# A change to a kernel

A Trainium2 kernel in Tile for eight cores. Each change is traced through the code before it is run; then its result is given, and at the end why.

## The inputs

From the reference program:

~~~python
kernel_name = 'mk_flamingo_gated_d1_seqx_r4_e62d9c'
~~~

The reference program's inputs, by name, type and shape, before any split over the cores:

~~~text
x: bfloat16 [32, 128, 256]
ctx_1024: bfloat16 [32, 128, 256]
g_xattn: bfloat16 [1]
g_ffn: bfloat16 [1]
L0_xattn_Wt: bfloat16 [128, 128]
L0_xattn_Wp: bfloat16 [128, 128]
L0_xattn_Wg: bfloat16 [128, 128]
L0_xattn_Wz: bfloat16 [8, 16, 16]
L0_xattn_gamma: bfloat16 [128]
L0_xattn_beta: bfloat16 [128]
L0_ffn_Wq: bfloat16 [512, 256]
L0_ffn_keys: bfloat16 [4, 128, 2, 64]
L0_ffn_down_embed: bfloat16 [4096, 256]
L0_ffn_up_embed: bfloat16 [4096, 256]
L0_ffn_Wg: bfloat16 [1024, 256]
L0_ffn_Wu: bfloat16 [1024, 256]
L0_ffn_Wd: bfloat16 [256, 1024]
~~~

## The kernel

This version passes the check below.

~~~python
import concourse.bass as bass
from concourse import mybir
BF = mybir.dt.bfloat16
F32 = mybir.dt.float32
U32 = mybir.dt.uint32
U16 = mybir.dt.uint16
ALU = mybir.AluOpType
AF = mybir.ActivationFunctionType
AX = mybir.AxisListType
PSUM = bass.MemoryType.PSUM
P = 128
NB = 4
D = 256
NIX = 32
EPS = 1e-5
def input_shard_spec():
    s = (("core_a", "core_b", "hbm"), None, None)
    return {"x": s, "ctx_1024": s}
def kernel(tc, ins, outs):
    nc = tc.nc
    out = outs[0]
    V, S, T, G = nc.vector, nc.scalar, nc.tensor, nc.gpsimd
    RG = [list(range(8))]
    ET = mybir.EngineType
    with tc.tile_pool(name="const", bufs=1) as cp, tc.tile_pool(name="work", bufs=2) as wp:
        xr = ins["x"].rearrange("b c d -> c b d")
        cr = ins["ctx_1024"].rearrange("b c d -> c b d")
        xt = [cp.tile([P, 2, D], BF, name="xt%d" % i) for i in range(2)]
        ct = [cp.tile([P, 2, D], BF, name="ct%d" % i) for i in range(2)]
        wx = cp.tile([P, 3, P], BF, name="wx")
        wz = cp.tile([P, 16], BF, name="wz")
        gam = cp.tile([P, 4], BF, name="gam")
        nc.sync.dma_start(out=xt[0][:], in_=xr[:, 0:2])
        S.dma_start(out=wz[:], in_=ins["L0_xattn_Wz"].rearrange("g o c -> (g o) c"))
        nc.sync.dma_start(out=ct[0][:], in_=cr[:, 0:2])
        S.dma_start(out=wx[:, 0, :], in_=ins["L0_xattn_Wt"][:, :])
        nc.sync.dma_start(out=wx[:, 1, :], in_=ins["L0_xattn_Wp"][:, :])
        S.dma_start(out=wx[:, 2, :], in_=ins["L0_xattn_Wg"][:, :])
        nc.sync.dma_start(out=xt[1][:], in_=xr[:, 2:4])
        nc.sync.dma_start(out=ct[1][:], in_=cr[:, 2:4])
        keysT = cp.tile([P, 512], BF, name="keysT")
        wq = cp.tile([P, 4, D], BF, name="wq")
        for p in range(2):
            nc.sync.dma_start(
                out=wq[p * 64:(p + 1) * 64],
                in_=ins["L0_ffn_Wq"][p * 256:(p + 1) * 256, :].rearrange("(h n) d -> n h d", h=4),
            )
        nc.sync.dma_start_transpose(out=keysT[:], in_=ins["L0_ffn_keys"].rearrange("h k p n -> (h k) (p n)"))
        dnT = [cp.tile([P, 2, 2048], BF, name="dnT%d" % q) for q in range(2)]
        for q in range(2):
            nc.sync.dma_start_transpose(out=dnT[q][:], in_=ins["L0_ffn_down_embed"][q * 2048:(q + 1) * 2048, :])
        wgfT = cp.tile([P, 2, 1024], BF, name="wgfT")
        wufT = cp.tile([P, 2, 1024], BF, name="wufT")
        nc.sync.dma_start_transpose(out=wgfT[:], in_=ins["L0_ffn_Wg"][:, :])
        nc.sync.dma_start_transpose(out=wufT[:], in_=ins["L0_ffn_Wu"][:, :])
        wdT = cp.tile([P, 8, D], BF, name="wdT")
        nc.sync.dma_start_transpose(out=wdT[:], in_=ins["L0_ffn_Wd"][:, :])
        up = cp.tile([P, NIX, D], BF, name="up")
        nc.sync.dma_start(out=up[:], in_=ins["L0_ffn_up_embed"].rearrange("(a p) d -> p a d", p=P))
        mhalf = cp.tile([P, 8], F32, name="mhalf")
        G.memset(mhalf[:], -0.5)
        ones = cp.tile([P, P], BF, name="ones")
        G.memset(ones[:], 1.0)
        spun = cp.tile([P, 256], BF, name="spun")
        V.memset(spun[:], 0.0)
        warm = cp.tile([P, 2], F32, name="warm")
        S.activation(warm[:, 0:1], mhalf[:, 0:1], AF.Silu)
        ident = cp.tile([P, P], BF, name="ident")
        G.affine_select(out=ident[:], in_=ones[:], pattern=[[-1, P]], compare_op=ALU.is_equal, fill=0.0,
                        base=0, channel_multiplier=1)
        gm = cp.tile([P, 8, 16], BF, name="gm")
        G.affine_select(out=gm[:], in_=ones[:].rearrange("p (a b) -> p a b", b=16), pattern=[[-16, 8], [0, 16]],
                        compare_op=ALU.is_ge, fill=0.0, base=0, channel_multiplier=1)
        G.affine_select(out=gm[:], in_=gm[:], pattern=[[16, 8], [0, 16]],
                        compare_op=ALU.is_ge, fill=0.0, base=15, channel_multiplier=-1)
        for c, n in ((2, "g_xattn"), (3, "g_ffn")):
            G.dma_start(out=gam[:, c:c + 1], in_=ins[n].rearrange("(o c) -> o c", o=1).to_broadcast([P, 1]))
        for c, n in ((0, "gamma"), (1, "beta")):
            G.dma_start(out=gam[:, c:c + 1], in_=ins["L0_xattn_" + n].rearrange("(c o) -> c o", o=1))
        gm16 = cp.tile([P, P], F32, name="gm16")
        gth = cp.tile([P, 2], F32, name="gth")
        tgg = cp.tile([P, 2], F32, name="tgg")
        hnc = [cp.tile([P, D], F32, name="hnc%d" % b) for b in range(NB)]
        hnT = [cp.tile([P, 2, 2 * P], BF, name="hnT%d" % i) for i in range(2)]
        AT = cp.tile([P, 2, 1024], BF, name="AT")
        sil = [cp.tile([P, NIX, 2 * P], BF, name="sil%d" % i) for i in range(2)]
        aT = [cp.tile([P, 8, 2 * P], BF, name="aT%d" % i) for i in range(2)]
        mine = [cp.tile([P, D], BF, name="mine%d" % b) for b in range(3)]
        every = [cp.tile([P, 8, D], BF, name="every%d" % b) for b in range(NB)]
        last_m = [cp.tile([P, P], BF, name="last_m%d" % c) for c in range(2)]
        with tc.tile_pool(name="psm", bufs=3, space=PSUM) as pm:
            pw_cm = tc.tile_pool(name="ps1", bufs=1, space=PSUM)
            ps = pw_cm.__enter__()
            wxT = cp.tile([P, 2, P], BF, name="wxT")
            w2T = cp.tile([P, P], BF, name="w2T")
            def fold_pg():
                ptr = pm.tile([P, 2, P], BF, name="mm")
                for i in range(2):
                    T.transpose(ptr[:, i, :], wx[:, 1 + i, :], ident[:])
                S.activation(wxT[:], ptr[:], AF.Copy)
            wzbT = cp.tile([P, P], BF, name="wzbT")
            def fold_z():
                wzbd = cp.tile([P, 8, 16], BF, name="wzbd")
                V.tensor_tensor(out=wzbd[:], in0=gm[:], in1=wz[:].unsqueeze(1).to_broadcast([P, 8, 16]), op=ALU.mult)
                ptr2 = pm.tile([P, P], BF, name="mm")
                T.transpose(ptr2[:], wzbd[:].rearrange("p a b -> p (a b)"), ident[:])
                S.activation(wzbT[:], ptr2[:], AF.Copy)
            def fold_t():
                pw2 = pm.tile([P, P], F32, name="mm")
                T.matmul(pw2[:], lhsT=wx[:, 0, :], rhs=wzbT[:], start=True, stop=True)
                S.activation(w2T[:], pw2[:], AF.Copy)
            class Pair:
                def __init__(self, hf):
                    self.hf, self.x2, self.c2 = hf, xt[hf], ct[hf]
                def new(self, shape, name, dt=F32):
                    t = cp.tile(shape, dt, name="%s_%d" % (name, self.hf))
                    setattr(self, name, t)
                    return t
                def rsqrt(self, name, var):
                    ve = self.new([P, 2], "ve" + name)
                    V.tensor_scalar(ve[:], var, EPS, None, op0=ALU.add)
                    G.tensor_tensor(out=self.new([P, 2], name)[:], in0=ve[:], in1=mhalf[:, :2], op=ALU.pow)
                def x_stats(self):
                    st, mv = self.new([P, 2, 6], "st"), self.new([P, 2, 2], "mv")
                    for i in range(2):
                        V.bn_stats(st[:, i, :], self.x2[:, i, :])
                    for i in range(2):
                        V.bn_aggr(mv[:, i, :], st[:, i, :])
                    self.rsqrt("rs", mv[:, :, 1])
                def x_shift(self):
                    V.scalar_tensor_tensor(out=self.new([P, 2], "nb")[:], in0=self.mv[:, :, 0], scalar=-1.0, in1=self.rs[:],
                                           op0=ALU.mult, op1=ALU.mult)
                def x_norm(self, i):
                    if i == 0:
                        self.new([P, 2, D], "xn", BF)
                    S.activation(self.xn[:, i, :], self.x2[:, i, :], AF.Identity, bias=self.nb[:, i:i + 1], scale=self.rs[:, i:i + 1])
                def p_mm(self):
                    self.pp = ps.tile([P, 2, D], F32, name="pp")
                    T.matmul(self.pp[:], lhsT=wxT[:, 0, :], rhs=self.xn[:], start=True, stop=True)
                def g_mm0(self):
                    self.pg = ps.tile([P, 2, D], F32, name="pg")
                    T.matmul(self.pg[:], lhsT=wxT[:, 1, :], rhs=self.c2[:], start=True, stop=True)
                def g_mm1(self):
                    S.activation(self.new([P, 2, D], "gsb")[:], self.pg[:], AF.Copy)
                def y_mm(self):
                    self.py = ps.tile([P, 2, D], F32, name="py%d" % self.hf)
                    T.matmul(self.py[:], lhsT=w2T[:], rhs=self.c2[:], start=True, stop=True)
                def zt_(self):
                    zt = self.new([P, 2, D], "z")
                    S.activation(zt[:], self.c2[:], AF.Copy, scale=gth[:, 0:1])
                def z_(self):
                    G.tensor_tensor(out=self.z[:], in0=self.z[:], in1=self.x2[:], op=ALU.add)
                def y_stats(self):
                    sp = self.new([P, 2, 3], "sp")
                    sty, mvy = self.new([P, 2, 6], "sty"), self.new([P, 2, 2], "mvy")
                    for i in range(2):
                        V.bn_stats(sty[:, i, :], self.py[:, i, :])
                    for i in range(2):
                        V.bn_aggr(mvy[:, i, :], sty[:, i, :])
                def y_sums(self):
                    sp, mvy = self.sp, self.mvy
                    V.tensor_copy(sp[:, :, 1], mvy[:, :, 0])
                    V.tensor_tensor(out=sp[:, :, 2], in0=mvy[:, :, 0], in1=mvy[:, :, 0], op=ALU.mult)
                    V.tensor_tensor(out=sp[:, :, 2], in0=sp[:, :, 2], in1=mvy[:, :, 1], op=ALU.add)
                def att(self):
                    sp = self.sp
                    for i in range(2):
                        jk = wp.tile([P, D], BF, name="jk")
                        V.scalar_tensor_tensor(out=jk[:], in0=self.pp[:, i, :], scalar=2.0, in1=self.gsb[:, i, :],
                                               op0=ALU.mult, op1=ALU.mult, accum_out=sp[:, i, 0:1])
                def sums(self):
                    self.pgs = pm.tile([P, 2, 3], F32, name="mm")
                    T.matmul(self.pgs[:], lhsT=gm16[:], rhs=self.sp[:], start=True, stop=True)
                def a_var(self):
                    gs, t1, t2 = self.new([P, 2, 3], "gs"), self.new([P, 2], "t1"), self.new([P, 2], "t2")
                    V.tensor_copy(gs[:], self.pgs[:])
                    V.tensor_tensor(out=t1[:], in0=gs[:, :, 1], in1=gs[:, :, 1], op=ALU.mult)
                    V.tensor_tensor(out=t2[:], in0=gs[:, :, 0], in1=gs[:, :, 0], op=ALU.mult)
                    V.tensor_tensor(out=t1[:], in0=gs[:, :, 2], in1=t1[:], op=ALU.subtract)
                    V.tensor_tensor(out=t2[:], in0=t1[:], in1=t2[:], op=ALU.mult)
                    self.rsqrt("rv", t2[:])
                def h_(self):
                    sc = self.new([P, 2], "sc")
                    V.scalar_tensor_tensor(out=sc[:], in0=self.gs[:, :, 0], scalar=tgg[:, 0:1], in1=self.rv[:], op0=ALU.mult, op1=ALU.mult)
                    sth, mvh = self.new([P, 2, 6], "sth"), self.new([P, 2, 2], "mvh")
                    for i in range(2):
                        b = 2 * self.hf + i
                        V.scalar_tensor_tensor(out=hnc[b][:], in0=self.py[:, i, :], scalar=sc[:, i:i + 1], in1=self.z[:, i, :],
                                               op0=ALU.mult, op1=ALU.add)
                    for i in range(2):
                        V.bn_stats(sth[:, i, :], hnc[2 * self.hf + i][:])
                    for i in range(2):
                        V.bn_aggr(mvh[:, i, :], sth[:, i, :])
                    self.rsqrt("rs2", mvh[:, :, 1])
                    cb = self.new([P, 2], "cb")
                    V.tensor_tensor(out=cb[:], in0=sc[:], in1=self.gs[:, :, 1], op=ALU.mult)
                    V.tensor_scalar(cb[:], cb[:], -1.0, tgg[:, 1:2], op0=ALU.mult, op1=ALU.add)
                def h_norm(self):
                    nb2 = self.new([P, 2], "nb2")
                    V.scalar_tensor_tensor(out=nb2[:], in0=self.mvh[:, :, 0], scalar=-1.0, in1=self.rs2[:], op0=ALU.mult, op1=ALU.mult)
                    hns = []
                    for i in range(2):
                        hn = wp.tile([P, D], BF, name="hn")
                        S.activation(hn[:], hnc[2 * self.hf + i][:], AF.Identity, bias=nb2[:, i:i + 1], scale=self.rs2[:, i:i + 1])
                        hns.append(hn)
                    for i in range(2):
                        hn = hns[i]
                        pt = pm.tile([P, 2, P], BF, name="mm")
                        for k in range(2):
                            T.transpose(pt[:, k, :], hn[:, k * P:(k + 1) * P], ident[:])
                        S.activation(hnT[self.hf][:, :, i * P:(i + 1) * P], pt[:], AF.Copy)
                def h_shift(self):
                    for i in range(2):
                        b = 2 * self.hf + i
                        G.tensor_scalar(hnc[b][:], hnc[b][:], self.cb[:, i:i + 1], None, op0=ALU.add)
            def fold_keys():
                for dc in range(2):
                    for p in range(2):
                        pa = pm.tile([P, 512], F32, name="mm")
                        for h in range(4):
                            T.matmul(pa[:, h * P:(h + 1) * P], lhsT=wq[p * 64:(p + 1) * 64, h, dc * P:(dc + 1) * P],
                                     rhs=keysT[p * 64:(p + 1) * 64, h * P:(h + 1) * P], start=True, stop=True)
                        S.activation(AT[:, dc, p * 512:(p + 1) * 512], pa[:], AF.Copy)
            sims = {}
            def score(b):
                if b == 0:
                    halves = [ps.tile([P, 512], F32, name=n) for n in ("pg", "pp")]
                    keep = [h[:].rearrange("p (h k) -> p h k", k=P) for h in halves]
                else:
                    sim = cp.tile([P, 8, P], F32, name="sim%d" % b)
                    keep = [sim[:, 0:4, :], sim[:, 4:8, :]]
                for hf in range(2):
                    pS = halves[hf] if b == 0 else pm.tile([P, 512], F32, name="mm")
                    for k in range(2):
                        T.matmul(pS[:], lhsT=hnT[b // 2][:, k, (b % 2) * P:(b % 2 + 1) * P],
                                 rhs=AT[:, k, hf * 512:(hf + 1) * 512], start=(k == 0), stop=(k == 1))
                    if b:
                        S.activation(keep[hf], pS[:], AF.Copy)
                sims[b] = keep
            def down(pr, u0, u1):
                for u in range(u0, u1):
                    pw = pm.tile([P, 2, 256], F32, name="mm")
                    for i in range(2):
                        ix = 2 * u + i
                        for k in range(2):
                            T.matmul(pw[:, i], lhsT=dnT[ix // 16][:, k, (ix % 16) * P:(ix % 16 + 1) * P], rhs=hnT[pr][:, k, :],
                                     start=(k == 0), stop=(k == 1))
                    S.activation(sil[pr][:, 2 * u:2 * u + 2, :], pw[:], AF.Silu)
            def mlp(pr, u0, u1):
                for u in range(u0, u1):
                    ev = []
                    for w, f, n in ((wgfT, AF.Silu, "sg"), (wufT, AF.Copy, "su")):
                        pw = pm.tile([P, 2, 256], F32, name="mm")
                        for i in range(2):
                            c = 2 * u + i
                            for k in range(2):
                                T.matmul(pw[:, i], lhsT=w[:, k, c * P:(c + 1) * P], rhs=hnT[pr][:, k, :],
                                         start=(k == 0), stop=(k == 1))
                        e = wp.tile([P, 2, 256], BF, name=n, bufs=4)
                        S.activation(e[:], pw[:], f)
                        ev.append(e)
                    gated.append((pr, u, ev))
            gated = []
            def gate(n, E):
                for pr, u, ev in gated[:n]:
                    E.tensor_tensor(out=aT[pr][:, 2 * u:2 * u + 2, :], in0=ev[0][:], in1=ev[1][:], op=ALU.mult)
                del gated[:n]
            iota = cp.tile([P, P], BF, name="iota")
            iota8 = cp.tile([P, 8, 8, 8], BF, name="iota8")
            st_ = {}
            def pick_a(b):
                sim = sims.pop(b)
                m8 = wp.tile([P, 8, 8], F32, name="m8")
                mi = wp.tile([P, 8, 8], U32, name="mi")
                for i in range(9):
                    if i < 8:
                        V.max(out=m8[:, i, :], in_=sim[i // 4][:, i % 4, :])
                        yield
                    if i > 0:
                        V.max_index(out=mi[:, i - 1, :], in_max=m8[:, i - 1, :], in_values=sim[(i - 1) // 4][:, (i - 1) % 4, :])
                        yield
                cand = wp.tile([P, 4, 8, 8], F32, name="cand")
                V.tensor_tensor(out=cand[:], in0=m8[:, 0:4, :].unsqueeze(3).to_broadcast([P, 4, 8, 8]),
                                in1=m8[:, 4:8, :].unsqueeze(2).to_broadcast([P, 4, 8, 8]), op=ALU.add)
                yield
                mib = wp.tile([P, 8, 8], BF, name="mib")
                V.tensor_copy(mib[:], mi[:])
                yield
                s8 = wp.tile([P, 4, 8], F32, name="s8")
                pk = wp.tile([P, 4, 8], U16, name="pk")
                for h in range(5):
                    if h < 4:
                        V.max(out=s8[:, h, :], in_=cand[:, h].rearrange("p a b -> p (a b)"))
                        yield
                    if h > 0:
                        V.max_index(out=pk[:, h - 1, :], in_max=s8[:, h - 1, :], in_values=cand[:, h - 1].rearrange("p a b -> p (a b)"))
                        yield
                dd = wp.tile([P, 4, 8], F32, name="dd")
                V.tensor_tensor(out=dd[:], in0=s8[:], in1=s8[:, :, 0:1].to_broadcast([P, 4, 8]), op=ALU.subtract)
                yield
                ab = wp.tile([P, 2, 32, 2], U16, name="ab")
                pk2 = pk[:].rearrange("p h k -> p (h k)").unsqueeze(2).to_broadcast([P, 32, 2])
                V.tensor_scalar(ab[:, 0], pk2, 3, None, op0=ALU.logical_shift_right)
                yield
                V.tensor_scalar(ab[:, 1], pk2, 7, None, op0=ALU.bitwise_and)
                yield
                eq = wp.tile([P, 8, 8, 8], BF, name="eq")
                st_[b] = (dd, eq, mib, ab)
                V.tensor_tensor(out=eq[:].rearrange("p s k (a t) -> p (s k) a t", t=2),
                                in0=iota8[:].rearrange("p s k (a t) -> p (s k) a t", t=2),
                                in1=ab[:].rearrange("p s k t -> p (s k) t").unsqueeze(2).to_broadcast([P, 64, 4, 2]), op=ALU.is_equal)
                yield
            def pick_t(b):
                th = wp.tile([P, 4, 8], F32, name="th")
                S.activation(th[:], st_[b][0][:], AF.Tanh, scale=0.5)
                st_[b] += (th,)
            hot = {}
            def pick_b(b):
                dd, eq, mib, ab, th = st_.pop(b)
                V.tensor_tensor(out=eq[:], in0=eq[:], in1=mib[:].unsqueeze(2).to_broadcast([P, 8, 8, 8]), op=ALU.mult)
                yield
                idx = wp.tile([P, 8, 8], BF, name="idx")
                with nc.allow_low_precision("sum of one nonzero small integer"):
                    V.tensor_reduce(out=idx[:], in_=eq[:], axis=AX.X, op=ALU.add)
                yield
                dn = wp.tile([P, 4, 8], F32, name="dn")
                V.tensor_scalar(dn[:], th[:], -1.0, 1.0, op0=ALU.mult, op1=ALU.add)
                yield
                cl = wp.tile([P, 4, 8], BF, name="cl")
                V.tensor_scalar(cl[:], idx[:, 0:4], 31.5, 127.0, op0=ALU.is_ge, op1=ALU.mult)
                yield
                V.reciprocal(dn[:], dn[:])
                yield
                pack = wp.tile([P, 3, 4, 8], BF, name="pack")
                V.tensor_scalar(pack[:, 0], idx[:, 0:4], 31.0, None, op0=ALU.min)
                yield
                ee = wp.tile([P, 4, 8], F32, name="ee")
                V.scalar_tensor_tensor(out=ee[:], in0=th[:], scalar=1.0, in1=dn[:], op0=ALU.add, op1=ALU.mult)
                yield
                V.tensor_tensor(out=pack[:, 1], in0=idx[:, 4:8], in1=cl[:], op=ALU.max)
                yield
                zs = wp.tile([P, 4], F32, name="zs")
                V.tensor_reduce(out=zs[:], in_=ee[:], axis=AX.X, op=ALU.add)
                yield
                V.reciprocal(zs[:], zs[:])
                yield
                V.tensor_tensor(out=pack[:, 2], in0=ee[:], in1=zs[:].unsqueeze(2).to_broadcast([P, 4, 8]), op=ALU.mult)
                yield
                pT = wp.tile([P, 3, 32], BF, name="pT")
                V.transpose(out=pT[:].rearrange("p a b -> p (a b)"), in_=pack[:].rearrange("p a b c -> p (a b c)"))
                yield
                T2 = wp.tile([P, 3, 32, 2], BF, name="T2")
                V.tensor_copy(T2[:], pT[:].unsqueeze(3).to_broadcast([P, 3, 32, 2]))
                yield
                oA = wp.tile([P, 32, 32], BF, name="oA")
                oB = wp.tile([P, 32, P], BF, name="oB")
                hot[b] = (oA, oB)
                def pairs(ap):
                    return ap.rearrange("p g (a t) -> p g a t", t=2)
                def iot(n):
                    return iota[:, 0:n].rearrange("p (a t) -> p a t", t=2).unsqueeze(1).to_broadcast([P, 32, n // 2, 2])
                def row(r, n):
                    return T2[:, r].unsqueeze(2).to_broadcast([P, 32, n // 2, 2])
                V.tensor_tensor(out=pairs(oA[:]), in0=iot(32), in1=row(0, 32), op=ALU.is_equal)
                yield
                E = G if b < 3 else V
                E.tensor_tensor(out=pairs(oA[:]), in0=pairs(oA[:]), in1=row(2, 32), op=ALU.mult)
                V.tensor_tensor(out=pairs(oB[:]), in0=iot(P), in1=row(1, P), op=ALU.is_equal)
                yield
            def steps(gen, n=99):
                for _ in range(n):
                    if next(gen, 0) == 0:
                        return
            def zipped(u, v):
                live = [u, v]
                while live:
                    for g in list(live):
                        if next(g, 0) == 0:
                            live.remove(g)
            def spin(n):
                junk = ps.tile([P, 256], F32, name="junk")
                for _ in range(n):
                    T.matmul(junk[:], lhsT=ident[:], rhs=spun[:], start=True, stop=True)
            H0, H1 = Pair(0), Pair(1)
            with tc.manual_schedule(engines={ET.PE, ET.Activation, ET.DVE, ET.Pool}):
                H0.x_stats()
                spin(8)
                fold_pg()
                fold_z()
                V.tensor_scalar(gm16[:], gm[:].rearrange("p a b -> p (a b)"), 1.0 / 16.0, None, op0=ALU.mult)
                H0.x_shift()
                H1.x_stats()
                H0.g_mm0()
                H0.x_norm(0)
                fold_t()
                spin(2)
                H0.y_mm()
                H0.x_norm(1)
                H0.p_mm()
                H0.y_stats()
                H0.y_sums()
                H0.g_mm1()
                H1.x_shift()
                S.activation(gth[:], gam[:, 2:4], AF.Tanh)
                spin(11)
                H0.att()
                H0.sums()
                H0.zt_()
                H0.z_()
                V.tensor_scalar(tgg[:], gam[:, 0:2], gth[:, 0:1], None, op0=ALU.mult)
                H1.g_mm0()
                H1.y_mm()
                H1.g_mm1()
                spin(6)
                H1.x_norm(0)
                H1.x_norm(1)
                H1.p_mm()
                H0.a_var()
                H1.zt_()
                fold_keys()
                spin(12)
                H1.y_stats()
                H1.z_()
                H0.h_()
                H1.y_sums()
                H1.att()
                H1.sums()
                H0.h_norm()
                H1.a_var()
                score(0)
                score(1)
                a0 = pick_a(0)
                down(0, 0, 4)
                H1.h_()
                steps(a0, 5)
                H1.h_norm()
                G.iota(iota8[:], pattern=[[0, 8], [0, 8], [1, 8]], base=0, channel_multiplier=0, allow_small_or_imprecise_dtypes=True)
                G.iota(iota[:], pattern=[[1, P]], base=0, channel_multiplier=0, allow_small_or_imprecise_dtypes=True)
                H0.h_shift()
                H1.h_shift()
                for e in every:
                    G.tensor_copy(e[:, 0, 0:1], hnc[3][:, 0:1])
                steps(a0)
            pw_cm.__exit__(None, None, None)
            with tc.tile_pool(name="psG", bufs=1, space=PSUM) as pG, tc.tile_pool(name="pso", bufs=1, space=PSUM) as pso, \
                    tc.collective(replica_groups=RG, shared_outs=[e[:] for e in every], sems=5) as cc:
                gXs = {}
                def spread(b, q):
                    oA, oB = hot[b]
                    if q == 0:
                        gXs[b] = wp.tile([P, NIX, P], BF, name="gX")
                    gX = gXs[b]
                    pg4 = pG.tile([P, 4, 16, 32], F32, name="pg4")
                    for g in range(16):
                        for j in range(4):
                            T.matmul(pg4[:, j, g, :], lhsT=oB[32 * j:32 * j + 32, 16 * q + g, :],
                                     rhs=oA[32 * j:32 * j + 32, 16 * q + g, :], start=True, stop=True,
                                     tile_position=(32 * j, 0))
                    for j in range(4):
                        t0 = 32 * j + 16 * q
                        S.activation(gX[:, :, t0:t0 + 16].rearrange("p x g -> p g x"), pg4[:, j], AF.Copy)
                def weigh(b, E, c0=0, c1=4):
                    gX = gXs[b]
                    for c in range(c0, c1):
                        cs = slice(8 * c, 8 * c + 8)
                        E.tensor_tensor(out=gX[:, cs, :], in0=gX[:, cs, :], in1=sil[b // 2][:, cs, (b % 2) * P:(b % 2 + 1) * P],
                                        op=ALU.mult)
                def send(src, dst, sem):
                    inc = cc.remote_dma_broadcast_einops(dst, src, remote_sem=sem, repeat="R p f -> S p R f")
                    cc.wait_inc(sem, inc, acquire=[dst])
                def store(b):
                    nc.sync.dma_start(out=out.rearrange("(r b) c d -> b c r d", r=8)[b], in_=every[b][:])
                pos = {}
                def fin_mm(b, lo, hi):
                    if lo == 0:
                        pos[b] = pm.tile([P, D], F32, name="mm") if b == 1 else pso.tile([P, D], F32, name="po")
                    ts = slice((b % 2) * P, (b % 2 + 1) * P)
                    for n in range(lo, hi):
                        l, r = (aT[b // 2][:, n, ts], wdT[:, n, :]) if n < 8 else (gXs[b][:, n - 8, :], up[:, n - 8, :])
                        T.matmul(pos[b][:], lhsT=l, rhs=r, start=(n == 0), stop=(n == 39))
                def fin_out(b):
                    V.scalar_tensor_tensor(out=mine[b][:], in0=pos[b][:], scalar=gth[:, 1:2], in1=hnc[b][:],
                                           op0=ALU.mult, op1=ALU.add)
                    send(mine[b][:], every[b][:], cc.sems[b])
                    store(b)
                def spread_last(b, q):
                    oA, oB = hot[b]
                    if q == 0:
                        gXs[b] = wp.tile([P, NIX, P], BF, name="gX")
                    gX = gXs[b]
                    xs = slice(16 * q, 16 * q + 16)
                    t0 = (b % 2) * P
                    pg4 = pG.tile([P, 4, 32, 16], F32, name="pg4")
                    for g in range(32):
                        for j in range(4):
                            T.matmul(pg4[:, j, g, :], lhsT=oB[32 * j:32 * j + 32, g, :], rhs=oA[32 * j:32 * j + 32, g, xs],
                                     start=True, stop=True, tile_position=(32 * j, 0))
                    wt = sil[b // 2][:, :, t0:t0 + P]
                    xa, xv = slice(16 * q, 16 * q + 8), slice(16 * q + 8, 16 * q + 16)
                    g4 = pg4[:].rearrange("p j g x -> p (j g) x")
                    S.activation(gX[:, xa, :].rearrange("p x t -> p t x"), g4[:, :, 0:8], AF.Copy)
                    V.tensor_tensor(out=gX[:, xv, :].rearrange("p x t -> p t x"), in0=g4[:, :, 8:16],
                                    in1=wt[:, xv, :].rearrange("p x t -> p t x"), op=ALU.mult)
                    V.tensor_tensor(out=gX[:, xa, :], in0=gX[:, xa, :], in1=wt[:, xa, :], op=ALU.mult)
                dcs = [slice(c * P, (c + 1) * P) for c in range(2)]
                def fin_last_mlp(b):
                    pos[b] = [pm.tile([P, P], F32, name="mm") for _ in range(2)]
                    for c in range(2):
                        for i in range(8):
                            T.matmul(pos[b][c][:], lhsT=aT[b // 2][:, i, (b % 2) * P:(b % 2 + 1) * P], rhs=wdT[:, i, dcs[c]],
                                     start=(i == 0), stop=False)
                def fin_last_up(b, x0, x1, c):
                    for ix in range(x0, x1):
                        T.matmul(pos[b][c][:], lhsT=gXs[b][:, ix, :], rhs=up[:, ix, dcs[c]], start=False, stop=(ix == NIX - 1))
                def fin_last_out(b):
                    for c in range(2):
                        V.scalar_tensor_tensor(out=last_m[c][:], in0=pos[b][c][:], scalar=gth[:, 1:2], in1=hnc[b][:, dcs[c]],
                                               op0=ALU.mult, op1=ALU.add)
                        send(last_m[c][:], every[b][:, :, dcs[c]], cc.sems[3 + c])
                    store(b)
                with tc.manual_schedule(engines={ET.PE, ET.Activation, ET.DVE, ET.Pool}):
                    down(0, 4, 8)
                    pick_t(0)
                    down(0, 8, 16)
                    score(2)
                    score(3)
                    zipped(pick_b(0), pick_a(1))
                    mlp(0, 0, 4)
                    gate(4, G)
                    pick_t(1)
                    spread(0, 0)
                    down(1, 0, 2)
                    spread(0, 1)
                    weigh(0, G, 0, 2)
                    down(1, 2, 10)
                    zipped(pick_b(1), pick_a(2))
                    weigh(0, G, 2, 4)
                    pick_t(2)
                    spread(1, 0)
                    down(1, 10, 12)
                    spread(1, 1)
                    weigh(1, G, 0, 2)
                    down(1, 12, 16)
                    mlp(1, 0, 4)
                    fin_mm(0, 0, 24)
                    zipped(pick_b(2), pick_a(3))
                    weigh(1, G, 2, 4)
                    pick_t(3)
                    spread(2, 0)
                    fin_mm(0, 24, 40)
                    spread(2, 1)
                    weigh(2, G, 2, 4)
                    fin_mm(1, 0, 40)
                    b3 = pick_b(3)
                    steps(b3, 1)
                    gate(1, V)
                    gate(1, V)
                    steps(b3, 3)
                    gate(1, V)
                    steps(b3, 3)
                    gate(1, V)
                    steps(b3, 3)
                    fin_out(0)
                    steps(b3, 1)
                    weigh(2, V, 0, 1)
                    steps(b3, 1)
                    weigh(2, V, 1, 2)
                    steps(b3, 2)
                    fin_out(1)
                    steps(b3)
                    fin_mm(2, 0, 32)
                    spread_last(3, 0)
                    fin_mm(2, 32, 40)
                    fin_last_mlp(3)
                    spread_last(3, 1)
                    fin_out(2)
                    fin_last_up(3, 0, 16, 0)
                    fin_last_up(3, 0, 16, 1)
                    fin_last_up(3, 16, 32, 0)
                    fin_last_up(3, 16, 32, 1)
                    fin_last_out(3)
~~~

## The check

Each version is built for the chip and then run in the instruction-level simulator with its race detector on. The run must end, and the outputs must be finite and agree with the reference within bounds. A version can fail by a data race, a semaphore race, a deadlock, NaN or inf, wrong values, a read of memory that it has not written, or a refusal by the build. The simulator fills memory that was never written with NaN and refuses most reads of bytes that still belong to an earlier tile. Tile gives a tile its slot at its first write; tiles of one tag take their slots in the order in which the code first writes them, while other ready work may be reordered; a deadlock over slots is found when the kernel is built. The race detector takes semaphore waits and drains, with what follows from them, as order. Queue order serves between TensorE's matmuls and transposes, except in the row-tile case below; on another engine it does not order a compute instruction's write after an earlier compute instruction's read, whatever the distance. It also counts as data races, when nothing orders them, two engines on one PSUM bank and 32-partition quadrant, reads included; two matmuls from different row tiles of one tiling mode into one bank and quadrant; and two Pool instructions in which different Q7 cores both read or both write the same 16 partitions, the cores being counted from each operand's start partition. A wait on an engine's compute instruction covers its earlier compute instructions. Most reads of SBUF or PSUM bytes last written under another tensor's name are refused, padding included.

## Change 1, to the kernel above

~~~diff
--- before.py
+++ after.py
@@ -363,7 +363,7 @@
                     return T2[:, r].unsqueeze(2).to_broadcast([P, 32, n // 2, 2])
                 V.tensor_tensor(out=pairs(oA[:]), in0=iot(32), in1=row(0, 32), op=ALU.is_equal)
                 yield
-                E = G if b < 3 else V
+                E = G if b == 0 else V
                 E.tensor_tensor(out=pairs(oA[:]), in0=pairs(oA[:]), in1=row(2, 32), op=ALU.mult)
                 V.tensor_tensor(out=pairs(oB[:]), in0=iot(P), in1=row(1, P), op=ALU.is_equal)
                 yield
@@ -532,25 +532,25 @@
                     down(1, 0, 2)
                     spread(0, 1)
                     weigh(0, G, 0, 2)
-                    down(1, 2, 10)
+                    down(1, 2, 9)
                     zipped(pick_b(1), pick_a(2))
                     weigh(0, G, 2, 4)
                     pick_t(2)
                     spread(1, 0)
-                    down(1, 10, 12)
+                    down(1, 9, 12)
                     spread(1, 1)
                     weigh(1, G, 0, 2)
                     down(1, 12, 16)
                     mlp(1, 0, 4)
-                    fin_mm(0, 0, 24)
                     zipped(pick_b(2), pick_a(3))
                     weigh(1, G, 2, 4)
+                    spread(2, 0)
                     pick_t(3)
-                    spread(2, 0)
-                    fin_mm(0, 24, 40)
+                    fin_mm(0, 0, 16)
                     spread(2, 1)
+                    fin_mm(0, 16, 40)
                     weigh(2, G, 2, 4)
-                    fin_mm(1, 0, 40)
+                    fin_mm(1, 0, 36)
                     b3 = pick_b(3)
                     steps(b3, 1)
                     gate(1, V)
@@ -559,23 +559,22 @@
                     gate(1, V)
                     steps(b3, 3)
                     gate(1, V)
-                    steps(b3, 3)
-                    fin_out(0)
-                    steps(b3, 1)
+                    steps(b3, 4)
                     weigh(2, V, 0, 1)
                     steps(b3, 1)
                     weigh(2, V, 1, 2)
-                    steps(b3, 2)
+                    steps(b3)
+                    fin_out(0)
+                    spread_last(3, 0)
+                    fin_mm(1, 36, 40)
                     fin_out(1)
-                    steps(b3)
-                    fin_mm(2, 0, 32)
-                    spread_last(3, 0)
-                    fin_mm(2, 32, 40)
+                    fin_mm(2, 0, 24)
+                    spread_last(3, 1)
+                    fin_mm(2, 24, 40)
                     fin_last_mlp(3)
-                    spread_last(3, 1)
-                    fin_out(2)
                     fin_last_up(3, 0, 16, 0)
                     fin_last_up(3, 0, 16, 1)
                     fin_last_up(3, 16, 32, 0)
+                    fin_out(2)
                     fin_last_up(3, 16, 32, 1)
                     fin_last_out(3)
~~~

### Trace

1. The diff, hunk by hunk.
 - `E = G if b == 0 else V`: the in-place multiply of `oA` for b = 1 and 2 moves from Pool to VectorE. Tile `oA`, tag "oA", 2 slots.
 - `down(1, 2, 9)` and `down(1, 9, 12)`: the split point of u moves from 10 to 9. Tags "mm"; buffer `sil[1]`.
 - `fin_mm(0, 0, 24)` leaves its place before `zipped(pick_b(2), pick_a(3))`. `spread(2, 0)` goes ahead of `pick_t(3)`, and the batch-0 sum becomes `fin_mm(0, 0, 16)`, `spread(2, 1)`, `fin_mm(0, 16, 40)`. Tags "gX" (2 slots), "pg4" (1), "po" (1).
 - `fin_mm(1, 0, 36)` leaves n = 36..39 for later. Tag "mm".
 - The tail: `fin_out(0)` after `steps(b3)`; `spread_last(3, 0)` before `fin_mm(1, 36, 40)`; `fin_mm(2, 0, 24)`, `spread_last(3, 1)`, `fin_mm(2, 24, 40)`; `fin_out(2)` between the last up-projections. Tags "gX", "pg4", "po", "mm"; semaphores `cc.sems[0..4]`.

2. The engine of the `oA` multiply. The VectorE form is already executed for b = 3 with identical shapes [128, 32, 16, 2], bf16, both operands in SBUF starting at partition 0, so the operand is legal for that engine. The reader is `spread`, `rhs=oA[...]`, traced after `pick_b` has ended for b = 1 and 2, so the dependency on the writer is recorded whichever engine writes. Closed.

3. The `down` split. Pair 1 still gets u = 0..1, 2..8, 9..11, 12..15, that is 16 units, each writing `sil[1][:, 2u:2u+2]`. All 32 columns are written before `weigh(2, G, 2, 4)`. "mm" tiles are evacuated within each unit by a ScalarE activation. Closed.

4. The batch-0 sum and batch-2 spread. First the slots. `gXs[b] = wp.tile([P, NIX, P], BF, name="gX")` comes from `wp`, `bufs=2`, without an override. First writes occur in order b = 0, 1, 2, 3. gX0 takes one slot at `spread(0, 0)`, gX1 the other at `spread(1, 0)`. gX2 is first written by the ScalarE copies of `spread(2, 0)`: `S.activation(gX[:, :, t0:t0 + 16]..., pg4[:, j], AF.Copy)`. At that point a slot is needed from gX0 or gX1.
 Readers of gX0: `weigh(0, ...)` on Pool and `fin_mm(0, ...)` for n = 8..39, `gXs[b][:, n - 8, :]`, on TensorE. Readers of gX1 include `fin_mm(1, ...)`, which comes later still. So the copies of `spread(2, 0)` cannot start until n = 39 of `fin_mm(0, ...)` has read gX0.

5. Question: does TensorE reach n = 39 without needing those copies? `pg4 = pG.tile([P, 4, 16, 32], F32, name="pg4")` is 4·16·32·4 = 8192 bytes per partition, four PSUM banks, and `pG` has `bufs=1`. The Trainium skill's PSUM page gives 8 banks; pm takes 3, pso 1 and pG 4, so no second pg4 exists.
 TensorE order in the old code: `fin_mm(0, 0, 24)`, matmuls of `spread(2, 0)`, `fin_mm(0, 24, 40)`, matmuls of `spread(2, 1)`. The 64 matmuls of `spread(2, 0)` need only the pg4 of (1, 1) evacuated; TensorE then runs n = 24..39, gX0 is freed, ScalarE copies, pg4 is freed, and `spread(2, 1)` goes on.
 TensorE order in the new code: matmuls of `spread(2, 0)`, `fin_mm(0, 0, 16)`, matmuls of `spread(2, 1)`, `fin_mm(0, 16, 40)`.

6. By hand through the new order. `spread(2, 0)`: 64 matmuls fill pg4. ScalarE comes to the copy j = 0 and waits for a gX slot. TensorE goes on to `fin_mm(0, 0, 16)`: n = 0..7 read aT[0], n = 8..15 read gX0 columns 0..7. Then `spread(2, 1)` makes a new pg4; its first matmul (g = 0, j = 0) needs the only slot, held by the pg4 of (2, 0) until its four ScalarE copies have read it. Those copies wait for gX0, whose remaining readers are n = 16..39 (columns 8..31), in `fin_mm(0, 16, 40)`, behind `spread(2, 1)` on TensorE.

7. Can order be changed to escape it? The block is `tc.manual_schedule(engines={ET.PE, ET.Activation, ET.DVE, ET.Pool})`, so TensorE and ScalarE follow the code order here. The TensorE skill page states MATMULs start and complete in program order, only LDWEIGHTS being pulled ahead. The cycle is therefore closed: TensorE `spread(2, 1)` → ScalarE copies of `spread(2, 0)` → gX0 slot → TensorE `fin_mm(0, 16, 40)`.

8. Could gX1 give the slot instead? Its readers are `weigh(1, ...)` and `fin_mm(1, 0, 36)` plus `fin_mm(1, 36, 40)`, all of the TensorE ones after `fin_mm(0, 16, 40)`. That lies even further behind the blocked matmul, so no slot comes from there.

9. The tail, briefly. gX3 in `spread_last(3, 0)` needs a slot; gX1's last reader n = 39 comes in `fin_mm(1, 36, 40)`, behind only the matmuls of `spread_last(3, 0)`, and the next pg4 is asked for later at `spread_last(3, 1)`. That order is sound, unlike step 6. "po" for b = 2 needs `fin_out(0)`, which VectorE issues ahead of the `spread_last(3, 0)` multiplies. `fin_out(2)` follows n = 39 of `fin_mm(2, ...)`. Each send keeps its own `cc.sems` entry. Nothing further is found.

10. Weighing: one fault, met on every schedule, since it rests on slot counts (gX 2, pg4 1) and fixed order. No data value or timing enters. A deadlock over slots is found when the kernel is built, so this should be the first failure: the scheduling would be expected to stop at the second pg4 of batch 2 or the gX2 write.

Verdict before the run: it deadlocks (chance of passing: 3 in 100).

### Result

The version deadlocked.

~~~text
concourse.bass_interp.DeadlockException: Deadlock detected!
Tile gX_1328 (needed by I-1394, InstActivation from kernel.py::461) is waiting for a slot of tag 'gX' (without tag= or offset=, a tile's tag is its name) of pool 'work' (bufs=2); all of that tag's slots are held by gX_1022, gX_758.
Tile pg4_1417 (needed by I-1418, InstMatmult from kernel.py::456) is waiting for a slot of tag 'pg4' (without tag= or offset=, a tile's tag is its name) of pool 'psG' (bufs=1); all of that tag's slots are held by pg4_1329.
If the tiles on a line above must be live at the same time, raise bufs= for their tag or give some of them another tag.
Core 0, ins I-1395, InstActivation from kernel.py::461 deadlocked waiting for instruction I-1394, InstActivation from kernel.py::461 to start in instruction I-1395
Core 0, ins I-1396, InstActivation from kernel.py::461 deadlocked waiting for instruction I-1395, InstActivation from kernel.py::461 to start in instruction I-1396
Core 0, ins I-1399, InstActivation from kernel.py::315 deadlocked waiting for instruction I-1397, InstActivation from kernel.py::461 to start in instruction I-1399
Core 0, ins I-1419, InstMatmult from kernel.py::456 deadlocked waiting for instruction I-1418, InstMatmult from kernel.py::456 to start in instruction I-1419
Core 0, ins I-1420, InstMatmult from kernel.py::456 deadlocked waiting for instruction I-1418, InstMatmult from kernel.py::456 to start in instruction I-1420
Core 0, ins I-1420, InstMatmult from kernel.py::456 deadlocked waiting for instruction
~~~

## Trying a fix

Step 6 found it: gX_1328 is gX2, wanted by copy I-1394 while gX_758 and gX_1022 hold both slots; pg4_1417 is wanted by `spread(2, 1)` matmul I-1418 while pg4_1329 is held. The batch-0 readers must precede `spread(2, 1)` on TensorE, so those two calls swap.

~~~diff
--- before.py
+++ after.py
@@ -548,6 +548,6 @@
                     pick_t(3)
                     fin_mm(0, 0, 16)
+                    fin_mm(0, 16, 40)
                     spread(2, 1)
-                    fin_mm(0, 16, 40)
                     weigh(2, G, 2, 4)
                     fin_mm(1, 0, 36)
~~~

TensorE now reaches n = 39 of batch 0 after only the matmuls of `spread(2, 0)`, so gX0 frees, the ScalarE copies run and pg4 frees. No tile is added. Batch 0 needs only aT[0] and Pool's earlier weighing. The tail, hidden until now, holds by count: gX3 takes gX1's slot after `fin_mm(1, 36, 40)`, "po" follows `fin_out(0)`, and "mm" needs three at most. A hidden race is the remaining risk, and a small one. Chance of passing: 93 in 100.

The patched version passed the check.

The pass confirms that the swap cures the fault and that the tail builds and runs; nothing was run on a chip. The patch gives up one part of the change, `spread(2, 1)` ahead of n = 16..39 of batch 0. A third `gX` slot could keep it, if 8192 more bytes per partition fit. "Batch 0 needs only aT[0] and Pool's earlier weighing" is false: `fin_mm` also reads `wdT` and `up`.

## Why change 1 failed

The rule comes from the message and the code: under a fixed order, a read that frees a slot may not stand behind work that needs that slot filled first. TensorE and ScalarE keep the code order here, both being listed in `tc.manual_schedule`. In the kernel that passed first, `fin_mm(0, 24, 40)` stood before `spread(2, 1)`, so gX0 was released first.

On a chip. The build stops while the instructions are being ordered, so no program exists and nothing reaches a chip.

The trace in hindsight. The verdict before the run was right. Steps 4 to 7 decided it. Their slot and order argument holds, but step 5 is wrong that the matmuls of `spread(2, 0)` "need only" the pg4 of (1, 1) evacuated: they also read the `oA` and `oB` that `pick_b(2)` writes. Neither of those waits for gX0, so the verdict does not change. Recounted: 16·4 = 64 matmuls in a spread, 4·16·32·4 = 8192 bytes for pg4, 3 + 1 + 4 = 8 banks, n = 16..39 as gX0 columns 8..31. The message settles the slot question of step 8: both slots were still held. Step 9's tail was never reached in the failing run; the patched version keeps its order and passed, so no second fault was hidden there.

To carry over. When reads of an old tile are moved behind a later producer under a fixed schedule, check whether anything that producer waits for, such as the copies that free its slot, itself needs the old tile's slot.
